# A change to a kernel

A Trainium2 kernel in raw Bass. Each change is traced through the code before it is run; then its result is given, and at the end why.

## The inputs

From the reference program:

~~~python
kernel_name = 'mk_decoder_postln_d4_seqx_r8_3918d8'
~~~

The reference program's inputs, by name, type and shape:

~~~text
x: float32 [8, 128, 256]
ctx_2048: float32 [8, 128, 256]
mask_BxS2_bk0: bool [8, 128]
L0_attn_w_qkv: float32 [3072, 256]
L0_attn_w_proj: float32 [256, 2048]
L0_xattn_Wq: float32 [512, 256]
L0_xattn_Wk: float32 [256, 64]
L0_xattn_Wv: float32 [256, 64]
L0_xattn_Wsk: float32 [256, 64]
L0_xattn_Wsv: float32 [256, 64]
L0_xattn_Wo: float32 [256, 256]
L0_ffn_weight: float32 [256, 256]
L0_ffn_lora_A: float32 [8, 16, 256]
L0_ffn_lora_B: float32 [8, 256, 16]
L0_ffn_router_w: float32 [8, 256]
L1_attn_Wq: float32 [256, 2048]
L1_attn_Wk: float32 [256, 2048]
L1_attn_Wv: float32 [256, 2048]
L1_attn_Wo: float32 [2048, 256]
L1_attn_lambda_init: float32 [16]
L1_xattn_gamma: float32 []
L1_ffn_gate_w: float32 [32, 256]
L1_ffn_Wg: float32 [32, 256, 96]
L1_ffn_Wu: float32 [32, 256, 96]
L1_ffn_Wd: float32 [32, 96, 256]
L1_ffn_cWg: float32 [16, 256, 128]
L1_ffn_cWu: float32 [16, 256, 128]
L1_ffn_cWd: float32 [16, 128, 256]
L2_attn_Wq: float32 [256, 256]
L2_attn_bq: float32 [256]
L2_attn_Wk: float32 [256, 256]
L2_attn_bk: float32 [256]
L2_attn_Wv: float32 [256, 256]
L2_attn_bv: float32 [256]
L2_attn_Wo: float32 [256, 256]
L2_attn_bo: float32 [256]
L2_xattn_w: float32 [256]
L2_xattn_u: float32 [256]
L2_ffn_Wg: float32 [16, 256]
L2_ffn_W1: float32 [16, 176, 256]
L2_ffn_W2: float32 [16, 256, 176]
L2_ffn_W3: float32 [16, 176, 256]
L2_ffn_W1s: float32 [352, 256]
L2_ffn_W2s: float32 [256, 352]
L2_ffn_W3s: float32 [352, 256]
L3_attn_in_proj_w: float32 [256, 1024]
L3_attn_conv_w: float32 [512, 1, 4]
L3_attn_conv_b: float32 [512]
L3_attn_x_proj_w: float32 [512, 160]
L3_attn_dt_proj_w: float32 [128, 512]
L3_attn_dt_proj_b: float32 [512]
L3_attn_out_proj_w: float32 [512, 256]
L3_attn_A_log: float32 [512, 16]
L3_attn_D_param: float32 [512]
L3_ffn_gate_w: float32 [8, 256]
L3_ffn_w1: float32 [8, 128, 256]
L3_ffn_w2: float32 [8, 256, 128]
L3_ffn_w3: float32 [8, 128, 256]
L3_ffn_sw1: float32 [128, 256]
L3_ffn_sw2: float32 [256, 128]
L3_ffn_sw3: float32 [128, 256]
~~~

## The kernel

This version passes the check below. Parts that the changes do not touch are left out, as marked.

~~~python
from collections import namedtuple
from contextlib import ExitStack
import numpy as np
import concourse.bass as bass
from concourse import mybir
F32 = mybir.dt.float32
F32R = mybir.dt.float32r
BF16 = mybir.dt.bfloat16
U16 = mybir.dt.uint16
U8 = mybir.dt.uint8
ALU = mybir.AluOpType
ACT = mybir.ActivationFunctionType
# ... lines 13 to 35 left out
NSEL = 24 + 32 + 25
def bits(a):
    return (np.ascontiguousarray(a, np.float32).view(np.uint32) >> 16).astype(np.uint16)
def constants():
# ... lines 40 to 59 left out
    al = np.zeros((128, 8, 512), np.float32)
# ... lines 61 to 68 left out
    sel = np.zeros((128, NSEL, 128), np.float32)
# ... lines 70 to 90 left out
class Signal:
    def __init__(self, sem, base):
        self.sem, self.base = sem, base
    def at(self, n):
        return self.sem, (self.base + n if n > 0 else 0)
class Engine:
    def __init__(self, e, sem):
        self.e, self.sem, self.n, self.seen = e, sem, 0, {}
    def wait_ge(self, sem, value):
        if value > self.seen.get(sem, 0):
            self.seen[sem] = value
            self.e.wait_ge(sem, value)
    def up(self):
        self.n += 1
        return 1
    def settle(self):
        self.wait_ge(self.sem, self.n)
    def mm(self, o, l, r, start, stop):
        return self.e.matmul(o, l, r, start=start, stop=stop, skip_group_check=True)
    def act(self, o, i, f, bias=0.0, scale=1.0):
        return self.e.activation(o, i, f, bias=bias, scale=scale)
    def tt(self, o, a, b, op):
        return self.e.tensor_tensor(o, a, b, op)
    def ts(self, o, a, s1, op0, s2=None, op1=None):
        if op1 is None:
            return self.e.tensor_scalar(o, a, s1, None, op0)
        return self.e.tensor_scalar(o, a, s1, s2, op0, op1)
    def st3(self, o, a, s, b, op0, op1):
        return self.e.scalar_tensor_tensor(out=o, in0=a, scalar=s, in1=b, op0=op0, op1=op1)
    def red(self, o, i, op, negate=None):
        return self.e.tensor_reduce(o, i, AX, op, negate=negate)
    def scan(self, o, a, b, initial, op0, op1):
        return self.e.tensor_tensor_scan(o, a, b, initial, op0, op1)
def build(nc, A, out):
    with ExitStack() as ctx:
        def sb(name, shape, dt=F32):
            return ctx.enter_context(nc.sbuf_tensor(name, shape, dt))
        def sem(name):
            return ctx.enter_context(nc.semaphore(name))
        X = sb("X", [128, 8, 256])
# ... lines 131 to 137 left out
        CR = sb("CR", [128, NSEL * 128], BF16)
# ... lines 139 to 146 left out
        with nc.sbuf_tensor("R1", [128, 12288], F32R) as R1:
            pass
        with nc.sbuf_tensor("R2", [128, 7168], F32R) as R2:
            with nc.sbuf_tensor("AR2", [128, 5120], F32) as AR2:
                pass
        banks = [ctx.enter_context(nc.psum_tensor(f"ps{i}", [128, 512], F32))[:, :] for i in range(8)]
        class Room:
            def __init__(self, *regions):
                self.left = [[t, 0, size] for t, size in regions]
            def take(self, n, dt=F32):
                w = n if dt != BF16 else (n + 1) // 2
                for r in self.left:
                    if r[1] + w <= r[2]:
                        a = r[0][:, r[1]:r[1] + w]
                        r[1] += w
                        return a.bitcast(dt) if dt == BF16 else a
                raise ValueError("no room")
            def ring(self, k, n):
                return [self.take(n) for _ in range(k)]
# ... lines 166 to 169 left out
        def stage(**counts):
            made = {}
            for name, n in counts.items():
                if name not in sems:
                    sems[name], sent[name] = sem("s_" + name), 0
                made[name] = Signal(sems[name], sent[name])
                sent[name] += n
            return namedtuple("Stage", made)(**made)
        s_own = {n: sem("s_own_" + n) for n in ("pe", "dve", "act", "pool", "sp")}
        s_x, s_c, s_n, s_y, s_al, s_sel, s_m, s_out = (sem("s_" + n) for n in ("x", "c", "n", "y", "al", "sel", "m", "out"))
        s_w = [sem(f"s_w{i}") for i in range(3)]
# ... lines 181 to 187 stand in the diff
        def cfc(n):
            return cf[:, CF[n][0]:CF[n][1]]
        def cbc(n):
            return cb[:, CB[n][0]:CB[n][1]]
        ident = cfc("id")
        identb = cbc("idb")
        alibi = CR[:, 0:8192].bitcast(F32).rearrange("p (g n) -> p g n", g=8)
        sel = CR[:, :].rearrange("p (i f) -> p i f", f=128)
        def tp(e, o, i):
            n = i.shape[0]
            return e.e.transpose(o, i, ident[0:n, 0:n])
# ... lines 199 to 202 left out
        def four(i):
            return slice(512 * i, 512 * (i + 1))
        def tok(b):
            return slice(128 * b, 128 * (b + 1))
        first_chunk = {}
        sizes = []
        for l in range(12):
            first_chunk[l] = len(sizes)
# ... lines 211 to 216 left out
        N = stage(added=96, aggr=96, rstd=96, normed=96, xturned=88, xt=88)
# ... lines 218 to 229 left out
        def dve_add(e, l, b, src, base=None, scalar=None):
            y = Y[:, b, :]
            need_x(e, l, b)
            if scalar is None:
                e.tt(y, src, X[:, b, :] if base is None else base, ALU.add).then_inc(N.added.sem, 1)
            else:
                e.st3(y, src, scalar, X[:, b, :], ALU.mult, ALU.add).then_inc(N.added.sem, 1)
# ... lines 237 to 240 left out
        def pool_rstd(e, l, b):
            e.wait_ge(*N.aggr.at(8 * l + b + 1))
            e.ts(rs[:, b:b + 1], mv[:, b, 1:2], 1e-5, ALU.add).then_inc(e.sem, e.up())
            e.settle()
            e.tt(rs[:, b:b + 1], rs[:, b:b + 1], half[:, b:b + 1], ALU.pow).then_inc(N.rstd.sem, 1)
        def dve_norm(e, l, b):
            e.wait_ge(*N.rstd.at(8 * l + b + 1))
            e.ts(X[:, b, :], Y[:, b, :], mv[:, b, 0:1], ALU.subtract, rs[:, b:b + 1], ALU.mult).then_inc(N.normed.sem, 1)
        def pe_turn_state(e, l, b):
# ... lines 250 to 252 left out
            tp(e, banks[7][:, 128:256], X[:, b, 128:256]).then_inc(N.xturned.sem, 1)
        def act_copy_state(e, l, b):
            e.wait_ge(*N.xturned.at(8 * l + b + 1))
            e.e.copy(XT[:, :, tok(b)], banks[7][:, 0:256].rearrange("p (c n) -> p c n", c=2)).then_inc(N.xt.sem, 1)
        class Halves:
            def __init__(self, l, T, hi, lo):
                self.l, self.T = l, T
                self.hi = hi.rearrange("p (c n) -> p c n", c=2)
                self.lo = lo.rearrange("p (c n) -> p c n", c=2)
            def act(self, e):
                need_room(e, self.l)
                for b in range(8):
                    need_xt(e, self.l, b)
                    e.e.copy(self.hi[:, :, tok(b)], XT[:, :, tok(b)]).then_inc(self.T.xh.sem, 1)
# ... lines 267 to 278 left out
        def pe_turn(e, E, T, n=4):
# ... lines 280 to 282 left out
        class GroupedAttention:
            def __init__(self, l):
                self.l = l
                room = Room((AR0, 11312), (AR2, 5120))
                rounded = Room((R2, 7168))
# ... lines 288 to 322 left out
            def products(g):
                heads = [("q", 0), ("q", 1)] + ([("k", 0)] if g % 2 == 0 else [])
                some = [(x, g, h, n) for n in range(2) for x, h in heads]
# ... lines 326 to 335 left out
            def parts(self, g):
# ... lines 337 to 340 left out
                some = [(wa[:, :, 256 * hf:256 * hf + 256], 0, first)]
# ... lines 342 to 347 left out
            def bank(self, job):
                return banks[self.place[job] % 2]
# ... lines 350 to 353 left out
            def pe_job(self, e, job):
# ... lines 355 to 372 left out
                else:
# ... lines 374 to 378 left out
                    wh, wl = self.half(self.WH, o, size), self.half(self.WL, o, size)
# ... lines 380 to 475 left out
            def act_split(self, e, g):
                T = self.T
                for src, o, part in self.parts(g):
                    e.wait_ge(*loaded(first_chunk[self.l] + g // 2))
                    if g:
                        e.wait_ge(*T.worked.at(self.place[self.products(g - 1)[-1]] + 1))
                    e.e.copy(self.half(self.WH, o, 2 * src.shape[2]), src).then_inc(T.wh.sem, 1)
# ... lines 483 to 550 left out
        class WindowAttention:
            def __init__(self, l):
# ... lines 553 to 555 left out
                rounded = Room((R1, 12288))
# ... lines 557 to 864 left out
        class DifferenceAttention:
            def __init__(self, l):
                self.l = l
                room = Room((AR0, 11312), (AR2, 5120))
                rounded = Room((R2, 7168))
# ... lines 870 to 903 left out
            def products(g):
                some = [(x, g, h, n) for n in range(2) for x in "qk" for h in range(2)]
# ... lines 906 to 919 left out
            def bank(self, job):
                return banks[self.place[job] % 2]
# ... lines 922 to 925 left out
            def pe_job(self, e, job):
                T, k = self.T, self.bank(job)
                self.need_bank(e, job)
                xh, xl = self.X.hi, self.X.lo
# ... lines 930 to 935 left out
                elif job[0] == "v":
# ... lines 937 to 939 left out
                    wh, wl = self.part(self.WH, 2), self.part(self.WL, 2)
# ... lines 941 to 945 left out
                else:
# ... lines 947 to 950 left out
                    wh, wl = self.part(self.WH, i), self.part(self.WL, i)
# ... lines 952 to 1064 left out
            def act_split(self, e, g):
                T = self.T
                for i, src in enumerate(self.parts(g)):
                    e.wait_ge(*loaded(first_chunk[self.l] + g // 2))
                    if g:
                        e.wait_ge(*T.worked.at(self.place[self.products(g - 1)[-1]] + 1))
                    e.e.copy(self.part(self.WH, i), src).then_inc(T.wh.sem, 1)
# ... lines 1072 to 1133 left out
        class Routing:
            def __init__(self, l, room, E, k):
                self.l, self.E, self.k = l, E, k
                def three_d(n):
                    return room.take(8 * n).rearrange("p (b e) -> p b e", b=8)
                self.lg, self.pad, self.mk, self.ex = three_d(E), three_d(E + 8), three_d(E), three_d(E)
                self.top, self.cut = three_d(8), three_d(8)
                self.m, self.s, self.s2 = room.take(8), room.take(8), room.take(8)
            def pe(self, e, wr, done):
                E = self.E
                need_room(e, self.l)
                e.wait_ge(s_c, 48)
                for b in range(8):
                    need_xt(e, self.l, b)
                    e.mm(banks[0][:, E * b:E * (b + 1)], XT[:, 0, tok(b)], wr[:, 0:E], True, False)
                    t = e.mm(banks[0][:, E * b:E * (b + 1)], XT[:, 1, tok(b)], wr[:, E:2 * E], False, True)
                t.then_inc(done.sem, 1)
# ... lines 1151 to 1189 left out
        class Lora:
            def __init__(self, l):
                self.l = l
                room = plain()
                self.R = Routing(l, room, 8, 2)
                self.a, self.at = room.ring(2, 128), room.ring(2, 128)
                w = chunk(first_chunk[l])
                self.wb = w[:, 0:512].rearrange("p (c n) -> p c n", c=2)
                self.wa = w[:, 512:768].rearrange("p (c n) -> p c n", c=2)
                self.wl, self.wr = w[:, 768:1024], w[:, 1024:1040]
                self.T = stage(logits=1, lessmax=1, lexped=1, ranked=8, weighted=8, turned=8, copied=8, wout=8)
                released[first_chunk[l]] = self.T.wout.at(8)
# ... lines 1202 to 1248 left out
            def act(self, e):
                T, l = self.T, self.l
                self.R.act_exp(e, T.lessmax, T.lexped)
                for i in range(11):
                    if 0 <= i - 2 < 8:
                        b = i - 2
                        e.wait_ge(*T.turned.at(b + 1))
                        e.wait_ge(*T.wout.at(b - 1))
                        e.e.copy(self.at[b % 2], banks[3][:, 0:128]).then_inc(T.copied.sem, 1)
                    if i >= 3:
                        act_copy_state(e, l, i - 3)
# ... lines 1260 to 1262 left out
        class ColumnAttention:
            def __init__(self, l):
                self.l = l
                room = plain()
                self.KB = room.ring(2, 2048)
                self.v4 = room.take(2 * 64 * 17).rearrange("p (c b e) -> p c b e", c=2, b=64)
                self.E, self.P = room.ring(4, 512), room.ring(3, 512)
                self.m = room.ring(4, 4)
                self.rc, self.ox = room.ring(2, 16), room.ring(2, 256)
                self.T = stage(ones=1, vplaced=2, keyed=8, scored=64, softed=64, exped=64, turned=64, copied=64, valued=64,
                               divided=8, upright=8)
            def pe(self, e):
                T, l = self.T, self.l
                need_room(e, l)
                for i in range(71):
# ... lines 1278 to 1292 left out
                    if 0 <= i - 2 < 64:
# ... lines 1294 to 1296 left out
                        pe_turn(e, self.E[j % 4], banks[3 + j % 2]).then_inc(T.turned.sem, 1)
                    if i < 64:
# ... lines 1299 to 1303 left out
                        e.mm(banks[i % 3], X[:, b, tok(qc)], self.KB[b % 2][:, four(hp)], True, True).then_inc(T.scored.sem, 1)
                    if i % 8 == 4 and i >= 12:
# ... lines 1306 to 1309 left out
                        tp(e, banks[7][:, 128:256], self.ox[b % 2][:, 128:256]).then_inc(T.upright.sem, 1)
                    if i % 8 == 6 and i >= 14:
                        pe_turn_state(e, l, i // 8 - 1)
            def dve(self, e):
                T, l = self.T, self.l
                need_room(e, l)
                for i in range(71):
                    b = i // 8 - 1
                    if i % 8 == 4 and i >= 12:
# ... lines 1319 to 1323 left out
                        e.ts(rc, rc, smc("gam"), ALU.mult).then_inc(e.sem, e.up())
                        e.settle()
                        e.wait_ge(*T.upright.at(b - 1))
                        e.tt(ox.rearrange("p (n d) -> p n d", n=16), o3[:, :, 0:16],
                             rc.unsqueeze(2).broadcast_to([128, 16, 16]), ALU.mult).then_inc(T.divided.sem, 1)
# ... lines 1329 to 1333 left out
                    if i < 64:
                        e.wait_ge(*T.scored.at(i + 1))
                        e.wait_ge(*T.turned.at(i - 3))
                        dve_soft(e, banks[i % 3], self.E[i % 4], self.m[i % 4], 2, 256, T.softed)
            def act(self, e):
                T, l = self.T, self.l
                e.wait_ge(*T.ones.at(1))
                for c in range(2):
                    e.e.copy(self.v4[:, c, :, 0:16], CT[:, c, :].rearrange("p (b d) -> p b d", d=16)).then_inc(T.vplaced.sem, 1)
                for i in range(71):
                    if 0 <= i - 2 < 64:
                        j = i - 2
                        e.wait_ge(*T.turned.at(j + 1))
                        e.wait_ge(*T.valued.at(j - 2))
                        e.e.copy(self.P[j % 3], banks[3 + j % 2]).then_inc(T.copied.sem, 1)
# ... lines 1349 to 1353 left out
            def pool(self, e):
# ... lines 1355 to 1357 left out
                for b in range(8):
                    e.wait_ge(s_y, 32)
                    e.wait_ge(*T.scored.at(8 * (b - 1)))
                    e.tt(self.KB[b % 2].rearrange("p (h n) -> p h n", h=8), CX[:, b, :].unsqueeze(1).broadcast_to([128, 8, 256]),
                         cfc("bm16").unsqueeze(2).broadcast_to([128, 8, 256]), ALU.mult).then_inc(T.keyed.sem, 1)
                    if b >= 2:
# ... lines 1364 to 1530 stand in the diff
            def pool(self, e):
# ... lines 1532 to 1557 stand in the diff
                e.settle()
                R.dve_top(e, self.clamped)
                R.dve_less_max(e, T.lessmax)
                e.wait_ge(*T.lexped.at(1))
                R.dve_mask(e)
                e.red(R.s, R.ex, ALU.add).then_inc(e.sem, e.up())
# ... lines 1564 to 1592 stand in the diff
                R.dve_logits(e, T.logits)
                R.dve_top(e, R.lg)
                R.dve_less_max(e, T.lessmax)
                e.wait_ge(*T.lexped.at(1))
                R.dve_share(e, R.s)
# ... lines 1598 to 1622 stand in the diff
                R.dve_logits(e, T.logits)
                e.ts(self.clamped, R.lg, CLAMP, ALU.min).then_inc(T.lessmax.sem, 1)
                e.wait_ge(*T.lessmax.at(1))
                R.dve_top(e, self.clamped)
                e.wait_ge(*T.lexped.at(1))
                e.ts(R.ex, R.ex, 1.0, ALU.add).then_inc(e.sem, e.up())
                e.settle()
                e.e.reciprocal(R.ex, R.ex).then_inc(e.sem, e.up())
# ... lines 1631 to 1644 stand in the diff
                self.l = l
                room = plain()
                w = chunk(first_chunk[l])
                self.ws = [w[:, 512 * i:512 * (i + 1)].rearrange("p (c n) -> p c n", c=2) for i in range(6)]
                self.q3 = room.take(2048).rearrange("p (c n) -> p c n", c=2)
                self.k3 = room.take(2048).rearrange("p (c n) -> p c n", c=2)
                self.v4 = room.take(8 * 16 * 17).rearrange("p (b h e) -> p b h e", b=8, h=16)
                self.tmp, self.KB = room.ring(4, 512), room.ring(4, 1024)
                self.E, self.P = room.ring(4, 512), room.ring(3, 512)
                self.m, self.rc = room.ring(4, 4), room.ring(2, 16)
                self.ox, self.oT = room.ring(2, 256), room.ring(2, 256)
                self.T = stage(ones=1, made=24, taken=24, roped=8, keyed=16, scored=32, softed=32, exped=32, turned=32,
                               copied=32, valued=32, divided=8, upright=8, lifted=8, biased=8, wout=8)
                released[first_chunk[l]] = self.T.wout.at(8)
            def made(self, n, x, c2, rot):
                return 12 * n + 4 * x + 2 * c2 + rot
            def pe(self, e):
                T, l = self.T, self.l
                need_room(e, l)
                e.wait_ge(*loaded(first_chunk[l]))
                for n in range(2):
                    for b in range(4 * n, 4 * n + 4):
                        need_xt(e, l, b)
                    for x in range(2):
                        for c2 in range(2):
                            for rot in range(2):
                                m = self.made(n, x, c2, rot)
                                wx = self.ws[2 * x + rot]
                                e.wait_ge(*T.taken.at(m - 1))
                                e.mm(banks[m % 2], wx[:, 0, tok(c2)], XT[:, 0, four(n)], True, False)
                                e.mm(banks[m % 2], wx[:, 1, tok(c2)], XT[:, 1, four(n)], False, True).then_inc(T.made.sem, 1)
# ... lines 1676 to 1681 left out
                for i in range(41):
# ... lines 1683 to 1694 left out
                    if 0 <= i - 3 < 32:
# ... lines 1696 to 1698 left out
                        pe_turn(e, self.E[j % 4], banks[(4, 6)[j % 2]]).then_inc(T.turned.sem, 1)
# ... lines 1700 to 1814 left out
        class WeightedKeyValues:
            def __init__(self, l):
# ... lines 1817 to 1921 left out
        class Mamba:
            def __init__(self, l):
# ... lines 1924 to 1957 left out
                self.T = stage(minusA=1, zeros=1, tapped=1, cleared=1, diagonal=1, made=8, filled=8, raised=6, summed4=2,
                               silued=8, xproj=8, squared=8, summed=8, pow=8, scaled8=8, turned8=8, split8=8, parts=2,
# ... lines 1960 to 1998 left out
            def pe_spread(self, e, q):
                T, n = self.T, q // 16
                e.wait_ge(*T.parts.at(n + 1))
                e.wait_ge(*T.Ccopied.at((q + 1) // 2))
                e.wait_ge(*T.Ctaken.at(q // 2))
                e.wait_ge(s_sel, 16)
                e.mm(banks[6], sel[0:96, 40 + q % 16, :], self.hi[n][0:96, :], True, True).then_inc(T.spreadC.sem, 1)
# ... lines 2006 to 2266 left out
                e.act(self.nA, smc("al"), ACT.Exp).then_inc(T.minusA.sem, 1)
# ... lines 2268 to 2333 left out
            def pool_parts(self, e, n):
                T, hi, mid, r = self.T, self.hi[n], self.mid, self.bcT
# ... lines 2336 to 2382 left out
        class MemoryAttention:
            def __init__(self, l):
                self.l = l
                room = plain()
                self.m8 = room.take(1024, BF16).bitcast(U8)[:, 0:1024]
                self.MF, self.MN, self.any = room.take(1024), room.take(1024), room.take(8)
                self.E, self.P = room.ring(2, 512), room.ring(2, 512)
                self.m, self.r = room.ring(2, 4), room.ring(2, 4)
                self.T = stage(scored=2, softed=2, exped=2, turned=2, copied=2, valued=8)
# ... lines 2392 to 2414 left out
            def dve(self, e):
# ... lines 2416 to 2419 left out
                e.ts(self.MN, self.MF, -1.0, ALU.add, 1e30, ALU.mult).then_inc(e.sem, e.up())
                e.red(self.any, self.MF.rearrange("p (b m) -> p b m", b=8), ALU.max).then_inc(e.sem, e.up())
                e.settle()
                for n in range(2):
# ... lines 2424 to 2426 left out
                    e.st3(E, banks[n], 0.0625, self.MF[:, four(n)], ALU.mult, ALU.mult).then_inc(e.sem, e.up())
                    e.settle()
                    e.tt(E, E, self.MN[:, four(n)], ALU.add).then_inc(e.sem, e.up())
                    e.settle()
                    e.red(m, e3, ALU.max).then_inc(e.sem, e.up())
                    e.settle()
                    e.tt(e3, e3, m.unsqueeze(2).broadcast_to([128, 4, 128]), ALU.subtract).then_inc(T.softed.sem, 1)
                    e.wait_ge(*T.exped.at(n + 1))
                    e.red(r, e3, ALU.add).then_inc(e.sem, e.up())
# ... lines 2436 to 2448 left out
            def act(self, e):
                T, l = self.T, self.l
                for n in range(2):
                    e.wait_ge(*T.softed.at(n + 1))
                    e.act(self.E[n], self.E[n], ACT.Exp).then_inc(T.exped.sem, 1)
                    e.wait_ge(*T.turned.at(n + 1))
                    e.e.copy(self.P[n], banks[4 + n]).then_inc(T.copied.sem, 1)
# ... lines 2456 to 2462 left out
        layers = [GroupedAttention(0), WindowAttention(1), Lora(2), DifferenceAttention(3), ColumnAttention(4),
# ... lines 2464 to 2466 left out
        for n in sizes:
            starts.append(starts[-1] + 128 * n)
        with nc.Block() as block:
            @block.sync
            def _(raw):
                e = Engine(raw, s_own["sp"])
                def weights(k):
# ... lines 2474 to 2479 stand in the diff
                e.e.dma_start(sm[:, :], A["small"]).then_inc(s_c, 16)
                e.e.dma_start(cf[:, :], A["cf"]).then_inc(s_c, 16)
                e.e.dma_start(X[:, :, :], A["xN"]).then_inc(s_n, 16)
                e.e.dma_start(CX[:, :, :], A["cN"]).then_inc(s_y, 16)
                e.e.dma_start(CT[:, :, :], A["cT"]).then_inc(s_y, 16)
                e.e.dma_start(alibi, A["alibi"]).then_inc(s_al, 16)
                for k in range(1, 5):
                    weights(k)
                layers[1].sp(e)
                weights(5)
# ... lines 2490 to 2500 stand in the diff
                e.wait_ge(s_out, 128)
            @block.tensor
            def _(raw):
                e = Engine(raw, s_own["pe"])
                for layer in layers:
                    layer.pe(e)
            @block.vector
            def _(raw):
                e = Engine(raw, s_own["dve"])
                for layer in layers:
                    layer.dve(e)
            @block.scalar
            def _(raw):
                e = Engine(raw, s_own["act"])
                for layer in layers:
                    layer.act(e)
            @block.gpsimd
            def _(raw):
# ... lines 2519 to 2521 left out
                for layer in layers:
# ... lines 2523 to 2526 left out
def pack(inputs):
# ... lines 2528 to 2533 left out
    if 0 in LAYERS:
        wq, wp = I["L0_attn_w_qkv"], I["L0_attn_w_proj"]
        for g in range(4):
            a = kt(wq[768 * g:768 * (g + 1)].T)
            b = wp.T[512 * g:512 * (g + 1)]
            ch.append(np.concatenate([a, kt(b)], 1))
# ... lines 2540 to 2568 left out
        def up(a, s):
            z = np.zeros((3200, 256), np.float32)
            z[0:2816] = a.reshape(2816, 256)
            z[2816:3168] = s
            return z
# ... lines 2574 to 2588 left out
    def row(a):
# ... lines 2590 to 2603 left out
    cf, cb, al, sel = constants()
# ... lines 2605 to 2627 left out
~~~

## The check

Each version is built for the chip and then run in the instruction-level simulator with its race detector on. The run must end, and the outputs must be finite and agree with the reference within bounds. A version can fail by a data race, a semaphore race, a deadlock, NaN or inf, wrong values, a read of memory that it has not written, or a refusal by the build. The simulator fills memory that was never written with NaN and refuses most reads of bytes that still belong to an earlier tile.

## Change 1, to the kernel above

~~~diff
--- before.py
+++ after.py
@@ -181,7 +181,9 @@
         s_q = [sem(f"s_q{i}") for i in range(2)]
         s_k = [sem(f"s_k{i}") for i in range(2)]
         s_b = [sem(f"s_b{i}") for i in range(2)]
+        s_sh, s_table = [sem(f"s_sh{i}") for i in range(3)], sem("s_table")
         sq = nc.dram_tensor("sq", (2, 2, 16, 3, 8, 512), F32).ap()
+        shd = nc.dram_tensor("shd", (48, 1024), F32).ap()
         sk = nc.dram_tensor("sk", (2, 2, 8, 3, 8, 512), F32).ap()
         def smc(n):
             return sm[:, SM[n][0]:SM[n][1]]
@@ -1364,167 +1366,179 @@
                         pool_rstd(e, l, b - 2)
                 for b in (6, 7):
                     pool_rstd(e, l, b)
+        shares_sent, tables_sent = [0, 0, 0], [0]
+        def side_by_side(u, width):
+            some, f = [], 0
+            while f < 128:
+                x = (128 * u + f) // width
+                n = min(128 - f, width * (x + 1) - 128 * u - f)
+                some.append((x, f, n))
+                f += n
+            return some
         class Experts:
-            def __init__(self, l, count, scaled_in, spreads):
-                self.l, self.count, self.scaled_in = l, count, scaled_in
+            LAG = 3
+            def __init__(self, l, count, entries, scaled_in):
+                self.l, self.count, self.entries, self.scaled_in = l, count, entries, scaled_in
                 self.room = room = Room((AR0, 11312))
                 rounded = Room((R1, 12288))
-                self.sg, self.tb = room.ring(3, 512), room.ring(3, 512)
-                self.bs = room.ring(2, 512) if scaled_in else None
+                self.sg, self.tb = room.ring(3, 512), room.ring(4, 512)
+                self.SH, self.shT = room.ring(3, 1024), room.take(1024)
+                self.c3 = room.take(8 * entries).rearrange("p (b e) -> p b e", b=8)
                 c2 = 2 * count
-                self.T = stage(xh=8, xs=8, wh=count, wl=count, gate=c2, value=c2, share=c2, gated=c2, upped=c2, weighted=c2,
-                               rounded=c2, rest=c2, down=c2, logits=1, lessmax=1, lexped=1, shares=spreads,
-                               turned=2 * spreads, spread=spreads, shcopied=c2 if scaled_in else 0,
-                               silued=c2 if scaled_in else 0)
+                self.T = stage(xh=8, xs=8, wh=count, wl=count, gate=c2, value=c2, gated=c2, upped=c2, weighted=c2,
+                               rounded=c2, rest=c2, down=c2, logits=1, lessmax=1, lexped=1, shares=1, shturned=2,
+                               shupright=2, silued=c2 if scaled_in else 0)
                 self.X = Halves(l, self.T, rounded.take(2048), rounded.take(2048))
-                self.WH, self.WL = rounded.ring(2, 768), rounded.ring(2, 768)
-                self.AL, self.AH = rounded.ring(2, 512), rounded.ring(2, 512)
-                self.where, u = [], 0
+                self.WH, self.WL = rounded.ring(3, 768), rounded.ring(3, 768)
+                self.AL, self.AH = rounded.ring(3, 512), rounded.ring(3, 512)
+                final = range(count - 3, count)
+                self.steps = [divmod(i, 2) for i in range(c2 - 6)] + [(u, n) for n in range(2) for u in final]
+                self.at = {un: i for i, un in enumerate(self.steps)}
+                self.where = []
                 for c, n in enumerate(CHUNKS[l]):
                     self.where += [(first_chunk[l] + c, i) for i in range(n // 768)]
                     released[first_chunk[l] + c] = self.T.wl.at(len(self.where))
+                tables_sent[0] += 16
+                self.table = tables_sent[0]
+                self.spread, self.next_share = [], 0
+                for u in range(count):
+                    shares_sent[u % 3] += 16 * len(self.rows(u))
+                    self.spread.append((s_sh[u % 3], shares_sent[u % 3]))
+            def done_with(self, u):
+                return max(self.at[u, 0], self.at[u, 1]) + 1 if u >= 0 else 0
             def weights(self, u):
                 c, o = self.where[u]
                 return chunk(c)[:, 768 * o:768 * (o + 1)]
             def bank(self, i, what):
-                return banks[4 + (3 * i + ("bgu" if self.scaled_in else "gub").index(what)) % 4]
-            def three_parts(self, E):
-                room = self.room
-                return dict(E=E, hi=room.take(1024, BF16), r=room.take(512), mid=room.take(512, BF16))
-            def pe_spread(self, e, S, cw3, s):
-                T, E = self.T, S["E"]
-                e.wait_ge(*T.shares.at(s + 1))
+                return banks[4 + 2 * (i % 2) + "gu".index(what)]
+            def sp_shares(self, e, upto):
+                T = self.T
+                while self.next_share < min(upto, self.count):
+                    u = self.next_share
+                    if u == 0:
+                        e.wait_ge(*T.shupright.at(2))
+                        e.e.dma_start(shd[0:self.entries], self.shT[0:self.entries, :]).then_inc(s_table, 16)
+                        e.wait_ge(s_table, self.table)
+                    e.wait_ge(*T.weighted.at(self.done_with(u - 3)))
+                    for x, f, n in self.rows(u):
+                        e.e.dma_start(self.SH[u % 3][f:f + n, :], shd[x].partition_broadcast(n)).then_inc(self.spread[u][0], 16)
+                    self.next_share += 1
+            def pe_turn_shares(self, e):
+                T = self.T
+                e.wait_ge(*T.shares.at(1))
                 for n in range(2):
-                    if s:
-                        e.wait_ge(*T.spread.at(s))
                     for b in range(4):
-                        t = tp(e, banks[n][0:E, tok(b)], cw3[:, 4 * n + b, :])
-                    t.then_inc(T.turned.sem, 1)
-            def dve_spread(self, e, S, s):
-                T, E, hi, r, mid = self.T, S["E"], S["hi"], S["r"], S["mid"]
-                e.e.memset(hi[0:96, :], 0.0).then_inc(e.sem, e.up())
+                        t = tp(e, banks[n][0:self.entries, tok(b)], self.c3[:, 4 * n + b, :])
+                    t.then_inc(T.shturned.sem, 1)
+            def act_turn_shares(self, e):
+                T = self.T
                 for n in range(2):
-                    k, sl = banks[n], four(n)
-                    e.wait_ge(*T.turned.at(2 * s + n + 1))
-                    e.settle()
-                    e.e.tensor_copy(hi[0:E, sl], k[0:E, :]).then_inc(e.sem, e.up())
-                    e.settle()
-                    e.tt(r[0:E, :], k[0:E, :], hi[0:E, sl], ALU.subtract).then_inc(e.sem, e.up())
-                    e.settle()
-                    e.e.tensor_copy(mid[0:E, :], r[0:E, :]).then_inc(e.sem, e.up())
-                    e.settle()
-                    e.tt(r[0:E, :], r[0:E, :], mid[0:E, :], ALU.subtract).then_inc(e.sem, e.up())
-                    e.settle()
-                    e.e.tensor_copy(hi[32:32 + E, sl], mid[0:E, :]).then_inc(e.sem, e.up())
-                    t = e.e.tensor_copy(hi[64:64 + E, sl], r[0:E, :])
-                    t.then_inc(e.sem, e.up()) if n == 0 else t.then_inc(T.spread.sem, 1)
-            def pe_step(self, e, i, hi, row):
-                T = self.T
-                u, n = divmod(i, 2)
-                wh, wl = self.WH[u % 2], self.WL[u % 2]
+                    e.wait_ge(*T.shturned.at(n + 1))
+                    e.e.copy(self.shT[0:self.entries, four(n)], banks[n][0:self.entries, :]).then_inc(T.shupright.sem, 1)
+            def pe_step(self, e, i):
+                T = self.T
+                u, n = self.steps[i]
+                wh, wl = self.WH[u % 3], self.WL[u % 3]
                 xh, xl, sl = self.X.hi, self.X.lo, four(n)
-                def share():
-                    e.wait_ge(*(T.upped.at(i - 1) if self.scaled_in else T.upped.at(i)))
-                    e.wait_ge(s_sel, 16)
-                    e.wait_ge(*T.spread.at(2 if row >= 24 and self.count == 40 else 1))
-                    e.mm(self.bank(i, "b"), sel[0:96, row, :], hi[0:96, sl], True, True).then_inc(T.share.sem, 1)
-                def product(what, o, done):
+                e.wait_ge(*T.wl.at(u + 1))
+                e.wait_ge(*T.xs.at(4 * n + 4))
+                for what, o, free, done in (("g", 0, T.gated, T.gate), ("u", 256, T.upped, T.value)):
                     k = self.bank(i, what)
-                    e.wait_ge(*T.wl.at(u + 1))
-                    e.wait_ge(*T.xs.at(4 * n + 4))
+                    e.wait_ge(*free.at(i - 1))
                     three(e, k, wh[:, o:o + 128], wl[:, o:o + 128], xh[:, 0, sl], xl[:, 0, sl], True, False)
                     three(e, k, wh[:, o + 128:o + 256], wl[:, o + 128:o + 256], xh[:, 1, sl], xl[:, 1, sl], False,
                           True).then_inc(done.sem, 1)
-                if self.scaled_in:
-                    share()
-                    e.wait_ge(*T.shcopied.at(i))
-                    product("g", 0, T.gate)
-                    e.wait_ge(*T.gated.at(i))
-                    product("u", 256, T.value)
-                else:
-                    e.wait_ge(*T.weighted.at(i - 1))
-                    product("g", 0, T.gate)
-                    e.wait_ge(*T.gated.at(i))
-                    product("u", 256, T.value)
-                    share()
             def pe_down(self, e, i):
                 T = self.T
-                u, n = divmod(i, 2)
-                wh, wl = self.WH[u % 2][:, 512:768], self.WL[u % 2][:, 512:768]
-                ah, al = self.AH[i % 2], self.AL[i % 2]
+                u, n = self.steps[i]
+                wh, wl = self.WH[u % 3][:, 512:768], self.WL[u % 3][:, 512:768]
+                ah, al = self.AH[i % 3], self.AL[i % 3]
                 e.wait_ge(*T.rest.at(i + 1))
                 for j in range(4):
                     k = banks[2 * n + j // 2]
                     t = three(e, k[:, 256 * (j % 2):256 * (j % 2 + 1)], ah[:, tok(j)], al[:, tok(j)], wh, wl,
                               u == 0 and j % 2 == 0, u == self.count - 1 and j % 2 == 1)
                 t.then_inc(T.down.sem, 1)
-            def pe_run(self, e, rows):
-                for i in range(2 * self.count + 1):
-                    if i < 2 * self.count:
-                        self.pe_step(e, i, *rows(i // 2))
-                    if i:
-                        self.pe_down(e, i - 1)
+            def pe(self, e):
+                T, c2 = self.T, 2 * self.count
+                self.R.pe(e, self.router, T.logits)
+                for i in range(c2 + self.LAG):
+                    if i < c2:
+                        self.pe_step(e, i)
+                    if i == 1:
+                        self.pe_turn_shares(e)
+                    if i == self.LAG:
+                        e.wait_ge(*T.shupright.at(2))
+                    if i >= self.LAG:
+                        self.pe_down(e, i - self.LAG)
                 if self.l < 11:
                     for b in range(8):
                         pe_turn_state(e, self.l, b)
             def dve_run(self, e):
-                T = self.T
-                for i in range(2 * self.count):
-                    s, a = self.sg[i % 3], self.tb[i % 3]
-                    if self.scaled_in:
-                        q = self.bs[i % 2]
-                        e.wait_ge(*T.shcopied.at(i + 1))
-                        e.wait_ge(*T.gate.at(i + 1))
-                        e.wait_ge(*T.weighted.at(i - 2))
-                        e.tt(s, self.bank(i, "g"), q, ALU.mult).then_inc(T.gated.sem, 1)
-                        e.wait_ge(*T.value.at(i + 1))
-                        e.wait_ge(*T.rest.at(i - 2))
-                        e.tt(a, self.bank(i, "u"), q, ALU.mult).then_inc(T.upped.sem, 1)
+                T, c2 = self.T, 2 * self.count
+                for j in range(c2 + 2):
+                    if j < c2:
+                        u, n = self.steps[j]
+                        s, a, q = self.sg[j % 3], self.tb[j % 4], self.SH[u % 3][:, four(n)]
+                        if self.scaled_in:
+                            e.wait_ge(*self.spread[u])
+                            e.wait_ge(*T.gate.at(j + 1))
+                            e.wait_ge(*T.weighted.at(j - 2))
+                            e.tt(s, self.bank(j, "g"), q, ALU.mult).then_inc(T.gated.sem, 1)
+                        else:
+                            e.wait_ge(*T.gated.at(j + 1))
+                            q = s
+                        e.wait_ge(*T.value.at(j + 1))
+                        e.wait_ge(*T.rest.at(j - 3))
+                        e.wait_ge(*T.rounded.at(j - 3))
+                        e.tt(a, self.bank(j, "u"), q, ALU.mult).then_inc(T.upped.sem, 1)
+                    i = j - 2
+                    if i >= 0:
+                        u, n = self.steps[i]
+                        a = self.tb[i % 4]
                         e.wait_ge(*T.upped.at(i + 1))
-                        e.wait_ge(*T.silued.at(i + 1))
-                        e.tt(a, a, s, ALU.mult).then_inc(T.weighted.sem, 1)
-                    else:
-                        e.wait_ge(*T.gated.at(i + 1))
-                        e.wait_ge(*T.value.at(i + 1))
-                        e.wait_ge(*T.rest.at(i - 2))
-                        e.tt(a, self.bank(i, "u"), s, ALU.mult).then_inc(T.upped.sem, 1)
-                        e.wait_ge(*T.upped.at(i + 1))
-                        e.wait_ge(*T.share.at(i + 1))
-                        e.tt(a, a, self.bank(i, "b"), ALU.mult).then_inc(T.weighted.sem, 1)
-                    e.wait_ge(*T.rounded.at(i + 1))
-                    e.wait_ge(*T.down.at(i - 1))
-                    e.tt(self.AL[i % 2], a, self.AH[i % 2], ALU.subtract).then_inc(T.rest.sem, 1)
-                l, c = self.l, self.count
+                        if self.scaled_in:
+                            e.wait_ge(*T.silued.at(i + 1))
+                            e.tt(a, a, self.sg[i % 3], ALU.mult).then_inc(T.weighted.sem, 1)
+                        else:
+                            e.wait_ge(*self.spread[u])
+                            e.tt(a, a, self.SH[u % 3][:, four(n)], ALU.mult).then_inc(T.weighted.sem, 1)
+                        e.wait_ge(*T.rounded.at(i + 1))
+                        e.wait_ge(*T.down.at(i - 2))
+                        e.tt(self.AL[i % 3], a, self.AH[i % 3], ALU.subtract).then_inc(T.rest.sem, 1)
+                l = self.l
                 for b in range(9):
                     if b < 8:
-                        e.wait_ge(*T.down.at(2 * c - 1 if b < 4 else 2 * c))
+                        e.wait_ge(*T.down.at(c2 - 3 if b < 4 else c2))
                         dve_add(e, l, b, banks[b // 2][:, 256 * (b % 2):256 * (b % 2 + 1)])
                     if b:
                         dve_norm(e, l, b - 1)
             def act_split(self, e, u):
                 T = self.T
                 e.wait_ge(*loaded(self.where[u][0]))
-                e.wait_ge(*T.down.at(2 * u - 2))
-                e.e.copy(self.WH[u % 2], self.weights(u)).then_inc(T.wh.sem, 1)
+                e.wait_ge(*T.down.at(self.done_with(u - 3)))
+                e.e.copy(self.WH[u % 3], self.weights(u)).then_inc(T.wh.sem, 1)
             def act_run(self, e):
-                T = self.T
-                for i in range(2 * self.count):
-                    s, a = self.sg[i % 3], self.tb[i % 3]
-                    if i % 2 and i // 2 + 1 < self.count:
-                        self.act_split(e, i // 2 + 1)
-                    if self.scaled_in:
-                        e.wait_ge(*T.share.at(i + 1))
-                        e.wait_ge(*T.upped.at(i - 1))
-                        e.e.copy(self.bs[i % 2], self.bank(i, "b")).then_inc(T.shcopied.sem, 1)
-                        e.wait_ge(*T.gated.at(i + 1))
-                        e.act(s, s, ACT.Silu).then_inc(T.silued.sem, 1)
-                    else:
-                        e.wait_ge(*T.gate.at(i + 1))
-                        e.wait_ge(*T.upped.at(i - 2))
-                        e.act(s, self.bank(i, "g"), ACT.Silu).then_inc(T.gated.sem, 1)
-                    e.wait_ge(*T.weighted.at(i + 1))
-                    e.wait_ge(*T.down.at(i - 1))
-                    e.e.copy(self.AH[i % 2], a).then_inc(T.rounded.sem, 1)
+                T, c2 = self.T, 2 * self.count
+                for j in range(c2 + 2):
+                    if j % 2 == 0 and j and j // 2 + 2 < self.count:
+                        self.act_split(e, j // 2 + 2)
+                    if j < c2:
+                        s = self.sg[j % 3]
+                        if self.scaled_in:
+                            e.wait_ge(*T.gated.at(j + 1))
+                            e.act(s, s, ACT.Silu).then_inc(T.silued.sem, 1)
+                        else:
+                            e.wait_ge(*T.gate.at(j + 1))
+                            e.wait_ge(*T.upped.at(j - 2))
+                            e.act(s, self.bank(j, "g"), ACT.Silu).then_inc(T.gated.sem, 1)
+                    if j == 1 and not self.scaled_in:
+                        self.act_turn_shares(e)
+                    i = j - 2
+                    if i >= 0:
+                        e.wait_ge(*T.weighted.at(i + 1))
+                        e.wait_ge(*T.down.at(i - 2))
+                        e.e.copy(self.AH[i % 3], self.tb[i % 4]).then_inc(T.rounded.sem, 1)
                 if self.l < 11:
                     for b in range(8):
                         act_copy_state(e, self.l, b)
@@ -1532,26 +1546,21 @@
                 T = self.T
                 for u in range(self.count):
                     e.wait_ge(*T.wh.at(u + 1))
-                    e.wait_ge(*T.down.at(2 * u - 2))
-                    e.tt(self.WL[u % 2], self.weights(u), self.WH[u % 2], ALU.subtract).then_inc(T.wl.sem, 1)
+                    e.wait_ge(*T.down.at(self.done_with(u - 3)))
+                    e.tt(self.WL[u % 3], self.weights(u), self.WH[u % 3], ALU.subtract).then_inc(T.wl.sem, 1)
                 for b in range(8):
                     pool_rstd(e, self.l, b)
         class LargeAndSmallExperts(Experts):
             def __init__(self, l):
-                super().__init__(l, 40, False, 2)
-                room = self.room
-                self.R = Routing(l, room, 32, 4)
-                self.clamped = room.take(256).rearrange("p (b e) -> p b e", b=8)
-                self.pair = room.take(128).rearrange("p (b e) -> p b e", b=8)
-                self.S1, self.S2 = self.three_parts(32), self.three_parts(16)
-            def pe(self, e):
-                R = self.R
-                R.pe(e, smc("r1"), self.T.logits)
-                self.pe_spread(e, self.S1, R.ex, 0)
-                self.pe_spread(e, self.S2, self.pair, 1)
-                self.pe_run(e, lambda u: (self.S1["hi"] if u < 24 else self.S2["hi"], u))
+                super().__init__(l, 40, 48, False)
+                self.R = Routing(l, self.room, 32, 4)
+                self.clamped = self.room.take(256).rearrange("p (b e) -> p b e", b=8)
+                self.router = smc("r1")
+            @staticmethod
+            def rows(u):
+                return side_by_side(u, 96) if u < 24 else [(8 + u, 0, 128)]
             def dve(self, e):
-                T, R = self.T, self.R
+                T, R, large, pair = self.T, self.R, self.c3[:, :, 0:32], self.c3[:, :, 32:48]
                 self.X.dve(e)
                 R.dve_logits(e, T.logits)
                 e.ts(self.clamped, R.lg, CLAMP, ALU.min).then_inc(e.sem, e.up())
@@ -1564,29 +1573,26 @@
                 e.settle()
                 e.e.reciprocal(R.s, R.s).then_inc(e.sem, e.up())
                 e.settle()
-                e.tt(R.ex, R.ex, R.s.unsqueeze(2).broadcast_to([128, 8, 32]), ALU.mult).then_inc(T.shares.sem, 1)
-                e.wait_ge(*T.shares.at(1))
-                e.red(self.pair, R.ex.rearrange("p b (e two) -> p b e two", two=2), ALU.add).then_inc(e.sem, e.up())
-                e.settle()
-                e.ts(self.pair, self.pair, 0.05, ALU.mult).then_inc(T.shares.sem, 1)
-                self.dve_spread(e, self.S1, 0)
-                self.dve_spread(e, self.S2, 1)
+                e.tt(large, R.ex, R.s.unsqueeze(2).broadcast_to([128, 8, 32]), ALU.mult).then_inc(e.sem, e.up())
+                e.settle()
+                e.red(pair, large.rearrange("p b (e two) -> p b e two", two=2), ALU.add).then_inc(e.sem, e.up())
+                e.settle()
+                e.ts(pair, pair, 0.05, ALU.mult).then_inc(T.shares.sem, 1)
                 self.dve_run(e)
             def act(self, e):
                 self.X.act(e)
-                self.act_split(e, 0)
+                for u in range(3):
+                    self.act_split(e, u)
                 self.R.act_exp(e, self.T.lessmax, self.T.lexped)
                 self.act_run(e)
         class SharedAndFourExperts(Experts):
             def __init__(self, l):
-                super().__init__(l, 25, False, 1)
+                super().__init__(l, 25, 17, False)
                 self.R = Routing(l, self.room, 16, 4)
-                self.c3 = self.room.take(8 * 17).rearrange("p (b e) -> p b e", b=8)
-                self.S = self.three_parts(17)
-            def pe(self, e):
-                self.R.pe(e, smc("r2"), self.T.logits)
-                self.pe_spread(e, self.S, self.c3, 0)
-                self.pe_run(e, lambda u: (self.S["hi"], 56 + u))
+                self.router = smc("r2")
+            @staticmethod
+            def rows(u):
+                return side_by_side(u, 176) if u < 22 else [(16, 0, 128)]
             def dve(self, e):
                 T, R = self.T, self.R
                 self.X.dve(e)
@@ -1598,25 +1604,22 @@
                 e.e.memset(self.c3[:, :, 16:17], 1.0).then_inc(e.sem, e.up())
                 e.settle()
                 e.tt(self.c3[:, :, 0:16], R.ex, R.mk, ALU.mult).then_inc(T.shares.sem, 1)
-                self.dve_spread(e, self.S, 0)
                 self.dve_run(e)
             def act(self, e):
                 self.X.act(e)
-                self.act_split(e, 0)
+                for u in range(3):
+                    self.act_split(e, u)
                 self.R.act_exp(e, self.T.lessmax, self.T.lexped)
                 self.act_run(e)
         class SharedAndTwoExperts(Experts):
             def __init__(self, l):
-                super().__init__(l, 9, True, 1)
-                room = self.room
-                self.R = Routing(l, room, 8, 2)
-                self.clamped = room.take(64).rearrange("p (b e) -> p b e", b=8)
-                self.c3 = room.take(8 * 9).rearrange("p (b e) -> p b e", b=8)
-                self.S = self.three_parts(9)
-            def pe(self, e):
-                self.R.pe(e, smc("r3"), self.T.logits)
-                self.pe_spread(e, self.S, self.c3, 0)
-                self.pe_run(e, lambda u: (self.S["hi"], 24 + u))
+                super().__init__(l, 9, 9, True)
+                self.R = Routing(l, self.room, 8, 2)
+                self.clamped = self.room.take(64).rearrange("p (b e) -> p b e", b=8)
+                self.router = smc("r3")
+            @staticmethod
+            def rows(u):
+                return [(u, 0, 128)]
             def dve(self, e):
                 T, R = self.T, self.R
                 self.X.dve(e)
@@ -1631,14 +1634,15 @@
                 e.e.memset(self.c3[:, :, 8:9], 1.0).then_inc(e.sem, e.up())
                 e.settle()
                 e.tt(self.c3[:, :, 0:8], R.ex, R.mk, ALU.mult).then_inc(T.shares.sem, 1)
-                self.dve_spread(e, self.S, 0)
                 self.dve_run(e)
             def act(self, e):
                 T = self.T
                 self.X.act(e)
-                self.act_split(e, 0)
+                for u in range(3):
+                    self.act_split(e, u)
                 e.wait_ge(*T.lessmax.at(1))
                 e.act(self.R.ex, self.R.lg, ACT.Exp, scale=-1.0).then_inc(T.lexped.sem, 1)
+                self.act_turn_shares(e)
                 self.act_run(e)
         class RotaryAttention:
             def __init__(self, l):
@@ -2474,6 +2478,11 @@
                     if k >= 3:
                         e.wait_ge(*released[k - 3])
                     e.e.dma_start(chunk(k), A["wts"][starts[k]:starts[k + 1]].rearrange("(p n) -> p n", p=128)).then_inc(s_w[k % 3], 16)
+                def released_by_shares(k):
+                    for l in (5, 8):
+                        c = k - first_chunk[l]
+                        if c >= 0:
+                            layers[l].sp_shares(e, 5 * (c + 1) + 3)
                 e.e.dma_start(XT[:, :, :], A["xT"]).then_inc(s_x, 16)
                 weights(0)
                 e.e.dma_start(cb[:, :].bitcast(U16), A["cb"]).then_inc(s_c, 16)
@@ -2490,11 +2499,14 @@
                 e.wait_ge(*layers[1].T.biased.at(64))
                 e.e.dma_start(CR[:, :].bitcast(U16), A["sel"]).then_inc(s_sel, 16)
                 for k in range(6, first_chunk[10]):
+                    released_by_shares(k - 3)
                     weights(k)
+                layers[8].sp_shares(e, 25)
                 need_room(e, 10)
                 e.e.dma_start(layers[10].m8, A["mask"].partition_broadcast(128)).then_inc(s_m, 16)
                 for k in range(first_chunk[10], len(sizes)):
                     weights(k)
+                layers[11].sp_shares(e, 9)
                 for b in range(8):
                     e.wait_ge(*N.normed.at(88 + b + 1))
                     e.e.dma_start(out[b], X[:, b, :]).then_inc(s_out, 16)
~~~

### Trace

1. Hunks in order.
 - Setup: semaphores `s_sh[0..2]` and `s_table`, and the DRAM tensor `shd` (48 x 1024).
 - `Experts.__init__`: SBUF rings `sg` x3, `tb` x4, `SH` x3, `shT`, `c3`; rounded rings `WH`, `WL`, `AH`, `AL` go to 3 slots; new `steps`, `at`, `done_with`.
 - Banks: "g" and "u" take 4+2*(i%2) and the next one. The share matmul is gone.
 - `sp_shares`, `pe_turn_shares`, `act_turn_shares`: shares go banks 0 and 1 -> `shT` -> `shd` -> `SH`.
 - `pe`: the down product runs `LAG = 3` steps late. `dve_run` and `act_run` run their second half two steps late.
 - `act_split` and `pool` wait on `down.at(done_with(u - 3))`.
 - Subclasses: `c3` sizes 48, 17, 9; `rows`; three splits before `act_run`.
 - SP block: `released_by_shares` before weights, and `sp_shares` tails.

2. Space. Layer 5 in AR0 (11312 words): sg 1536, tb 2048, SH 3072, shT 1024, c3 384 gives 8064. `Routing` with E=32 adds 256+320+256+256+64+64+24 = 1240, and `clamped` 256, total 9560. R1 (12288): 4096 for `Halves`, 4608 for WH and WL, 3072 for AL and AH, total 11776. Both fit, so `take` raises no "no room".

3. Row maps. `side_by_side(u, 96)` at u=23 starts at 2944: x=30 for 32 rows, then x=31 for 96 rows. With width 176, u=21 starts at 2688: x=15 for 128 rows. Units 24..39 of layer 5 take rows 32..47. All lie inside 48, 17 and 9 entries, so no index runs out.

4. Who writes `shd` before its first read? `sp_shares` waits `shupright.at(2)`, stores `shT[0:entries]`, then `e.wait_ge(s_table, self.table)`. The full 16 of that DMA precedes the broadcasts, and the Trainium skill's DMA page says only the full increment means that the data has landed. All entries of `c3` are written: layer 5 writes `large` (settled), then `pair`, whose instruction carries `shares`. This closes.

5. Banks 0 and 1. The logits matmul in bank 0 is read by DVE before `shares`, and the transposes wait `shares.at(1)`. `pe` waits `shupright.at(2)` at i=3 before the first down product. Could the transposes meet a product? `pe_step` uses banks 4..7 only. No conflict here.

6. Reuse of the g and u banks. `pe_step(i)` waits `gated.at(i - 1)` and `upped.at(i - 1)`. For i=2 that is 1, meaning step 0 was consumed; for i=4 it is 3, steps 0..2. This is right for banks alternating by two. Note for later: `pe_step(4)` needs `gated` of step 2.

7. ACT in layer 5, by hand. Before the run it does `act_split` for u=0,1,2; `done_with(-3..-1)` is 0, so `Signal.at` returns 0 and nothing blocks.
 - j=0: silu of step 0, `gated`=1. The split condition fails on `j`.
 - j=1: silu of step 1, `gated`=2, then `act_turn_shares`. PE has issued `pe_step(0)`, `pe_step(1)` and the transposes, so this completes.
 - j=2: `j // 2 + 2 < self.count` is 3 < 40, so `act_split(3)` comes first in the body. It executes `e.wait_ge(*T.down.at(self.done_with(u - 3)))` with u-3 = 0. Here `at[0,0]`=0 and `at[0,1]`=1, so `done_with(0)` = 2. ACT waits for `down` = base+2.

8. Can `down` reach 2 while ACT stands there? `down` is raised once per `pe_down`. `pe_down(0)` waits `T.rest.at(1)`. DVE raises `rest` for step 0 only after `e.wait_ge(*T.rounded.at(i + 1))`, i.e. `rounded.at(1)`. The sole increment of `rounded` is in `act_run`: `e.e.copy(self.AH[i % 3], self.tb[i % 4]).then_inc(T.rounded.sem, 1)`, with i = j-2 = 0 at j=2. That copy stands after `act_split(3)` in the same trip of the same engine. `rounded` is therefore 0, so `rest` is 0 and `down` is 0 relative to base. The cycle is ACT split(3) -> down 2 -> rest 1 -> rounded 1 -> ACT, behind the split.

9. Could another path satisfy that wait? The `Engine.seen` filter skips a wait only if ACT has already waited for as much on that semaphore. `Signal.base` is the sum of all increments promised by earlier stages, so base+2 exceeds what an earlier layer of this name waited for. The queue is also strictly in order: the Trainium skill's TensorE page gives ScalarE a strict FIFO, so the copy cannot overtake. A second closure exists as well: `gated` of step 2 follows the split in the same trip, `pe_step(4)` needs it, and `pe_down(1)` is issued only at i=4, after `pe_step(4)`.

10. Does it depend on timing? No engine but ACT raises `rounded`, and the wait is unconditional. Layer 5 always stops here.

11. The tail order of `steps`. Layer 5: units 0..36 take indices 0..73, then (37,0), (38,0), (39,0) at 74, 75, 76. `pe_step(76)` waits `wl.at(40)`, and Pool's WL for u=39 waits `down.at(done_with(36))` = 74. After loop i=75, PE has issued `pe_down(72)`, giving 73; `pe_down(73)` comes after `pe_step(76)`. This is a second cycle of the same kind, one short, behind the first. Unit 38 at index 75 needs 72, and 73 downs are not required there, so only the last unit fails.

12. SP. At c, `sp_shares(5(c+1)+3)` reaches u=5c+7, if chunks hold five units, and waits `weighted` of unit 5c+4, whose own shares were issued earlier. The chunk sizes `CHUNKS` are left out, but nothing here is met before step 7.

13. Tb and SH reuse before the stop. `tb[j % 4]` is rewritten after `rest.at(j - 3)` and `rounded.at(j - 3)`, which cover step j-4. `SH[u % 3]` is refilled only after `weighted` of u-3, which also separates the increments on `s_sh[u % 3]`. In layer 5 only units 0..2 are broadcast before the stop. No race appears ahead of the hang.

14. Weighing. Space, rows, table ordering and banks close. The certain fault met first is ACT at j=2 of layer 5, waiting for two down products that need a `rounded` copy standing behind that wait. The tail cycle of step 11 ranks second. The forecast is that the run never ends: a deadlock with ACT, DVE, PE and Pool all waiting in layer 5.

Verdict before the run: it deadlocks (chance of passing: 3 in 100).

### Result

The version deadlocked.

~~~text
DeadlockException: Deadlock detected!
simulate(): machine quiescent with 32 timeline(s) still parked — deadlock:
  core 0 I-15241: parked on SemWait { wait: SyncWait { sync_type: semaphore, id: 177, ant_name: Some("s_gated"), wait_mode: sem_ge_imm, wait_value: Some(3), wait_reg: None }, receive_overhead_ns: 11 }
  core 0 I-160: parked on SemWait { wait: SyncWait { sync_type: semaphore, id: 170, ant_name: Some("s_weighted"), wait_mode: sem_ge_imm, wait_value: Some(10), wait_reg: None }, receive_overhead_ns: 0 }
  core 0 I-20444: parked on SemWait { wait: SyncWait { sync_type: semaphore, id: 181, ant_name: Some("s_down"), wait_mode: sem_ge_imm, wait_value: Some(2), wait_reg: None }, receive_overhead_ns: 8 }
  core 0 I-22786: parked on SemWait { wait: SyncWait { sync_type: semaphore, id: 134, ant_name: Some("s_wh"), wait_mode: sem_ge_imm, wait_value: Some(40), wait_reg: None }, receive_overhead_ns: 8 }
  core 0 I-5877: parked on SemWait { wait: SyncWait { sync_type: semaphore, id: 180, ant_name: Some("s_rest"), wait_mode: sem_ge_imm, wait_value: Some(1), wait_reg: None }, receive_overhead_ns: 29 }
[cut]
~~~

## Trying a fix

Steps 7 to 9 found it: s_down 2 is ACT's split of unit 3, s_gated 3 DVE, s_rest 1 PE. The split must follow the `rounded` copy of step 2u - 5. Step 11's tail cycle needs `pe_down(73)` before `pe_step(76)`, hence `LAG = 2`.

~~~diff
--- before.py
+++ after.py
@@ -1377,5 +1377,5 @@
             return some
         class Experts:
-            LAG = 3
+            LAG = 2
             def __init__(self, l, count, entries, scaled_in):
                 self.l, self.count, self.entries, self.scaled_in = l, count, entries, scaled_in
@@ -1522,6 +1522,6 @@
                 T, c2 = self.T, 2 * self.count
                 for j in range(c2 + 2):
-                    if j % 2 == 0 and j and j // 2 + 2 < self.count:
-                        self.act_split(e, j // 2 + 2)
+                    if j % 2 == 0 and 3 <= j // 2 + 1 < self.count:
+                        self.act_split(e, j // 2 + 1)
                     if j < c2:
                         s = self.sg[j % 3]
~~~

The split of unit u now opens trip 2u - 2, after the copy of step 2u - 5, and PE issues that down product at trip 2u - 3. Unit 39 waits for 74 downs, which PE issues at trip 75, before `pe_step(76)`. The same arithmetic holds for 25 and 9 units. Ring reuse and space do not change. The remaining risk is a hidden fault in the SP order, which rests on left-out chunk sizes, or a race in code not yet reached. Chance of passing: 80 in 100.

The patched version passed the check.

The run bears out the forecast: the patched version completes and agrees with the reference within bounds, though it was not run on a chip. The patch cures the cycle. ACT now splits one unit ahead instead of two, and `LAG = 2` moves every down product one step nearer its gate product, although only the tail asks for it. Neither hunk was tested alone, so the need for `LAG = 2` rests on step 11's count.

## Why change 1 failed

The deciding rule comes from the code and a skill page: a wait holds everything behind it on its engine, and ScalarE's queue is strict FIFO. Before the change the split of unit u stood in trip 2u - 1 and waited for 2u - 2 downs, while ACT had already issued 2u - 1 `rounded` copies. The cycle has no timing in it, so a chip would hang too (not run).

The trace in hindsight. The forecast was right. Steps 7 and 8 decided it. The parked DVE instruction stands earlier than the `rounded.at(1)` of step 8, at `gated.at(3)`, the signal that step 9 adds, though step 9 ties it to `pe_step(4)`; PE stops before that, at `pe_down(0)`. The first result settles the first cycle only, since step 11's tail cycle was not reached. The patched version has neither and passes. Step 12 rested on the left-out `CHUNKS`.

To carry over. When a software pipeline is deepened and a buffer-reuse wait stands at the head of an in-order engine's trip, compare the count it needs with what that engine has itself enabled before that point, at the first trip and at a reordered tail.
